# A change to a kernel

A Trainium2 kernel in Tile for eight cores. Each change is traced through the code before it is run; then its result is given, and at the end why.

## The inputs

From the reference program:

~~~python
kernel_name = 'mk_flamingo_gated_d1_seqx_r8_f2a7e4'
~~~

The reference program's inputs, by name, type and shape, before any split over the cores:

~~~text
x: bfloat16 [16, 128, 256]
ctx_512: bfloat16 [16, 128, 64]
g_xattn: bfloat16 [1]
g_ffn: bfloat16 [1]
L0_ffn_up_weight: bfloat16 [1024, 256]
L0_ffn_down_weight: bfloat16 [256, 1024]
L0_ffn_up_scale: bfloat16 [1024]
L0_ffn_down_scale: bfloat16 [256]
L0_ffn_output_scale: bfloat16 [1]
~~~

## The kernel

This version passes the check below.

~~~python
from contextlib import ExitStack
from concourse import bass, mybir
from concourse.libnrt import get_dma_mask_from_physical
from concourse.libnrt import logical_to_physical_core_id
F32 = mybir.dt.float32
BF16 = mybir.dt.bfloat16
I32 = mybir.dt.int32
AX = mybir.AxisListType
ALU = mybir.AluOpType
ACTF = mybir.ActivationFunctionType
ET = mybir.EngineType
EPS = 1e-5
TINY = 2.0**-126
XS, US, CS = 2.0**70, 2.0**106, 2.0**76
KMAX = 196.0
def input_shard_spec():
    m = ("core_a", "core_b", "hbm")
    return {"x": (m, None, None), "ctx_512": (m, None, None)}
def kernel(tc, ins, outs):
    nc = tc.nc
    out = outs[0]
    x, ctx = ins["x"], ins["ctx_512"]
    V, S, T, P = nc.vector, nc.scalar, nc.tensor, nc.gpsimd
    with ExitStack() as es:
        sb = es.enter_context(tc.sbuf_pool(name="sb", bufs=1))
        wk = es.enter_context(tc.sbuf_pool(name="wk", bufs=2))
        ps_s = es.enter_context(tc.psum_pool(name="ps_s", bufs=2))
        ps_o = es.enter_context(tc.psum_pool(name="ps_o", bufs=2))
        ps_m = es.enter_context(tc.psum_pool(name="ps_m", bufs=2))
        xs = sb.tile([128, 2, 256], BF16, name="xs")
        cs = sb.tile([128, 2, 64], BF16, name="cs")
        upn = sb.tile([128, 8, 256], BF16, name="upn")
        dnn = sb.tile([128, 2, 1024], BF16, name="dnn")
        us = sb.tile([128, 8], BF16, name="us")
        dsb = sb.tile([128, 256], BF16, name="dsb")
        gs = sb.tile([128, 3], BF16, name="gs")
        ident = sb.tile([128, 128], BF16, name="ident")
        eps = sb.tile([128, 1], F32, name="eps")
        mhalf = sb.tile([128, 1], F32, name="mhalf")
        z = sb.tile([128, 2, 288], BF16, name="z")
        v9 = sb.tile([128, 2, 8, 9], BF16, name="v9")
        km = sb.tile([128, 2, 2, 4, 128], BF16, name="km")
        qt = sb.tile([128, 2, 2, 128], BF16, name="qt")
        upt = sb.tile([128, 2, 8, 128], BF16, name="upt")
        dnr = sb.tile([128, 8, 256], BF16, name="dnr")
        dnt = sb.tile([128, 8, 256], BF16, name="dnt")
        y = [sb.tile([128, 256], BF16, name=f"y{b}") for b in range(2)]
        recv = sb.tile([128, 8, 2, 256], BF16, name="recv")
        tg = sb.tile([128, 2], F32, name="tg")
        usf = sb.tile([128, 8], F32, name="usf")
        osf = sb.tile([128, 1], F32, name="osf")
        cb = sb.tile([128, 256], BF16, name="cb")
        wz = sb.tile([128, 256], BF16, name="wz")
        isd = 8.0 ** -0.5
        es.enter_context(tc.manual_schedule(engines={ET.PE, ET.Activation, ET.DVE, ET.SP}))
        nc.sync.dma_start(out=xs[:, 0, :], in_=x[0, :, :])
        S.dma_start(out=cs[:], in_=ctx[:, :, :].rearrange("b t c -> t b c"))
        S.preload_act_table_set("natural_log_exp_and_others")
        nc.sync.dma_start(out=xs[:, 1, :], in_=x[1, :, :])
        nc.sync.dma_start(out=upn[:], in_=ins["L0_ffn_up_weight"][:, :].rearrange("(p j) d -> p j d", p=128))
        nc.sync.dma_start(out=gs[:, 0:1], in_=ins["g_xattn"][:].partition_broadcast(128))
        nc.sync.dma_start(out=gs[:, 1:2], in_=ins["g_ffn"][:].partition_broadcast(128))
        nc.sync.dma_start(out=dnn[:], in_=ins["L0_ffn_down_weight"][:, :].rearrange("(c p) h -> p c h", p=128))
        nc.sync.dma_start(out=gs[:, 2:3], in_=ins["L0_ffn_output_scale"][:].partition_broadcast(128))
        nc.sync.dma_start(out=dsb[:], in_=ins["L0_ffn_down_scale"][:].partition_broadcast(128))
        nc.sync.dma_start(out=us[:], in_=ins["L0_ffn_up_scale"][:].rearrange("(p j) -> p j", p=128))
        V.memset(wz[:], 0.0)
        P.memset(ident[:], 1.0)
        P.affine_select(
            out=ident[:], in_=ident[:], compare_op=ALU.is_equal, fill=0.0, base=0,
            pattern=[[-1, 128]], channel_multiplier=1,
        )
        V.memset(z[:], 0.0)
        V.memset(v9[:], 1.0)
        V.memset(eps[:], EPS)
        V.memset(mhalf[:], -0.5)
        d = ps_s.tile([128, 512], F32, name="d", tag="s")
        def dummy(n):
            for _ in range(n):
                T.matmul(d[:, 0:256], lhsT=wz[:, 0:128], rhs=wz[:, 0:256], start=True, stop=True)
        dummy(11)
        csv = cs[:].rearrange("p b (k d) -> p b k d", k=8)
        zv = z[:, :, 24:280].rearrange("p b (k e) -> p b k e", k=8)[:, :, :, 0:8]
        ksq = sb.tile([128, 2, 64], F32, name="ksq")
        kn = sb.tile([128, 16], F32, name="kn")
        kbad = sb.tile([128, 16], F32, name="kbad")
        cnt = sb.tile([128, 1], F32, name="cnt")
        wz1 = sb.tile([128, 1], F32, name="wz1")
        V.memset(wz1[:], 1.0)
        fli = sb.tile([1, 1], I32, name="fli")
        fl = ps_o.tile([1, 1], F32, name="fl", tag="o")
        qp, st, mv, rs, xn, lv = [[None, None] for _ in range(6)]
        kp = {}
        def ln1_stats(b):
            st[b] = wk.tile([128, 6], F32, name="st", tag="st")
            V.bn_stats(st[b][:], xs[:, b, :])
        def ln1_aggr(b):
            mv[b] = wk.tile([128, 2], F32, name="mv", tag="mv")
            V.bn_aggr(mv[b][:], st[b][:])
        def ln1_ln(b):
            lv[b] = wk.tile([128, 1], F32, name="lnv", tag="lnv")
            S.activation(lv[b][:], mv[b][:, 1:2], ACTF.Ln, bias=eps[:])
        def ln1_exp(b):
            rs[b] = wk.tile([128, 1], F32, name="rst", tag="rst")
            S.activation(rs[b][:], lv[b][:], ACTF.Exp, scale=-0.5)
        def ln1_xn(b):
            xn[b] = wk.tile([128, 256], BF16, name="xn", tag="xn")
            V.tensor_scalar(xn[b][:], xs[:, b, :], mv[b][:, 0:1], rs[b][:], ALU.subtract, ALU.mult)
        def k_tr(b, c, pool, tag):
            kp[b, c] = pool.tile([128, 4, 128], BF16, name="kp", tag=tag)
            for g in range(4):
                T.transpose(kp[b, c][:, g, :], z[:, b, 128 * c + 24 - 8 * g : 128 * c + 152 - 8 * g], ident[:])
        def q_tr(b, pool, tag):
            qp[b] = pool.tile([128, 2, 128], BF16, name="qp", tag=tag)
            for c in range(2):
                T.transpose(qp[b][:, c, :], xn[b][:, c * 128 : c * 128 + 128], ident[:])
        stl, ptl, o = [None] * 8, [None] * 8, {}
        def qk(n):
            b, c, pr = n // 4, n // 2 % 2, n % 2
            s = stl[n] = ps_s.tile([128, 2, 4, 128], F32, name="s", tag="s")
            for g in range(4):
                for i in range(2):
                    r0 = 32 * (2 * pr + i)
                    T.matmul(s[:, i, g, :], lhsT=km[r0 : r0 + 32, b, c, g, :], rhs=qt[r0 : r0 + 32, b, c, :], start=True, stop=True)
        def ex(n):
            ptl[n] = wk.tile([128, 2, 4, 128], BF16, name="pt", tag="pt", bufs=3)
            S.activation(ptl[n][:], stl[n][:], ACTF.Exp, scale=isd)
        def pv(n):
            b, c, pr = n // 4, n // 2 % 2, n % 2
            if b == 0 and n == 0:
                ob = ps_o.tile([128, 32, 9], F32, name="o", tag="o")
                o[0] = ob
            elif n == 4:
                o[1] = ps_o.tile([128, 512], F32, name="o", tag="o")
                o[1, 0] = o[1][:, 0:216].rearrange("p (h e) -> p h e", e=9)
            elif n == 7:
                o[1, 1] = ps_o.tile([128, 8, 9], F32, name="o", tag="o")
            ot, h0 = (o[0], 8 * n) if b == 0 else (o[1, 1], 0) if n == 7 else (o[1, 0], 8 * (n - 4))
            for i in range(2):
                for g in range(4):
                    T.matmul(ot[:, h0 + i * 4 + g, :], lhsT=ptl[n][:, i, g, :], rhs=v9[:, b, 4 * c + 2 * pr + i, :], start=True, stop=True)
        wp = {}
        def up_tr(c):
            p = wp["u", c] = ps_m.tile([128, 8, 128], BF16, name="wp", tag="m")
            for j in range(8):
                T.transpose(p[:, j, :], upn[:, j, c * 128 : c * 128 + 128], ident[:])
        def up_ev(c):
            V.tensor_scalar(upt[:, c, :, :], wp["u", c][:], TINY, -TINY, ALU.min, ALU.max)
        dv = dnn[:].rearrange("p c (h j) -> p c h j", j=8)
        def dn_tr(q):
            p = wp["d", q] = ps_m.tile([128, 4, 256], BF16, name="wp", tag="m")
            for j4 in range(4):
                for c in range(2):
                    T.transpose(p[:, j4, c * 128 : c * 128 + 128], dv[:, c, :, q * 4 + j4], ident[:])
        def dn_ev(q):
            V.tensor_scalar(dnr[:, q * 4 : q * 4 + 4, :], wp["d", q][:], TINY, -TINY, ALU.min, ALU.max)
        def dn_sc(q):
            P.tensor_tensor(dnt[:, q * 2 : q * 2 + 2, :], dnr[:, q * 2 : q * 2 + 2, :], cb[:].unsqueeze(1).broadcast_to([128, 2, 256]), ALU.mult)
        x1, sm, t1, xc, xt, r2, hd, acc, nm = [[None, None] for _ in range(9)]
        rdt = {}
        st2 = wk.tile([128, 6], F32, name="st2")
        mv2 = wk.tile([128, 2], F32, name="mv2")
        ve = wk.tile([128, 1], F32, name="ve")
        st3 = wk.tile([128, 6], F32, name="st3")
        mv3 = wk.tile([128, 2], F32, name="mv3")
        ve3 = wk.tile([128, 1], F32, name="ve3")
        def norm(b):
            x1[b] = wk.tile([128, 256], F32, name="x1", tag="x1")
            sm[b] = wk.tile([128, 2], F32, name="sm", tag="sm")
            t1[b] = wk.tile([128, 32, 8], F32, name="t1", tag="t1")
            rd = wk.tile([128, 32], F32, name="rdf")
            V.reciprocal(rd[:], o[b][:, :, 8])
            V.tensor_tensor(t1[b][:], o[b][:, :, 0:8], rd[:].unsqueeze(2).broadcast_to([128, 32, 8]), ALU.mult)
            V.scalar_tensor_tensor(
                x1[b][:], t1[b][:].rearrange("p k d -> p (k d)"), tg[:, 0:1], xs[:, b, :], ALU.mult, ALU.add,
                accum_out=sm[b][:, 0:1],
            )
        part = ((0, 24), (24, 32))
        def norm_rd(b, c):
            if c == 0:
                x1[b] = wk.tile([128, 256], F32, name="x1", tag="x1")
                sm[b] = wk.tile([128, 2], F32, name="sm", tag="sm")
                t1[b] = wk.tile([128, 32, 8], F32, name="t1", tag="t1")
            n = part[c][1] - part[c][0]
            rdt[b, c] = wk.tile([128, n], F32, name=f"rd{c}")
            V.reciprocal(rdt[b, c][:], o[b, c][:, :, 8])
        def norm_t1(b, c):
            k0, k1 = part[c]
            V.tensor_tensor(t1[b][:, k0:k1, :], o[b, c][:, :, 0:8], rdt[b, c][:].unsqueeze(2).broadcast_to([128, k1 - k0, 8]), ALU.mult)
        def norm_x1(b, c):
            k0, k1 = part[c]
            V.scalar_tensor_tensor(
                x1[b][:, k0 * 8 : k1 * 8], t1[b][:, k0:k1, :].rearrange("p k d -> p (k d)"), tg[:, 0:1],
                xs[:, b, k0 * 8 : k1 * 8], ALU.mult, ALU.add, accum_out=sm[b][:, c : c + 1],
            )
        def center_m(b):
            nm[b] = wk.tile([128, 1], F32, name="nm", tag="nm")
            if b == 0:
                V.tensor_scalar(nm[b][:], sm[b][:, 0:1], -1.0 / 256, None, ALU.mult)
            else:
                V.tensor_scalar(nm[b][:], sm[b][:, 1:2], sm[b][:, 0:1], -1.0 / 256, ALU.add, ALU.mult)
        def center_x(b):
            xc[b] = wk.tile([128, 256], BF16, name="xc", tag="xc")
            V.tensor_scalar(xc[b][:], x1[b][:], nm[b][:], None, ALU.add)
        def x_tr(b):
            xp = wp["x", b] = ps_m.tile([128, 2, 128], BF16, name="xp", tag="m")
            for c in range(2):
                T.transpose(xp[:, c, :], xc[b][:, c * 128 : c * 128 + 128], ident[:])
        def xt_ev(b):
            xt[b] = wk.tile([128, 2, 128], BF16, name="xt", tag="xt")
            V.tensor_scalar(xt[b][:], wp["x", b][:], XS, None, ALU.mult)
        def up_mm(b, j, h):
            for c in range(2):
                T.matmul(h, lhsT=upt[:, c, j, :], rhs=xt[b][:, c, :], start=c == 0, stop=c == 1)
        def relu(b, j, h, eng):
            if eng == "V":
                V.tensor_scalar(hd[b][:, j, :], h, usf[:, j : j + 1], 0.0, ALU.mult, ALU.max)
            else:
                S.activation(hd[b][:, j, :], h, ACTF.Relu, scale=usf[:, j : j + 1])
        def dn_mm(b, j):
            if j == 0:
                acc[b] = ps_m.tile([128, 256], F32, name="a", tag="m")
            T.matmul(acc[b][:], lhsT=hd[b][:, j, :], rhs=dnt[:, j, :], start=j == 0, stop=j == 7)
        def warm(n):
            for _ in range(n):
                T.matmul(o[1][:, 256:512], lhsT=wz[:, 0:128], rhs=wz[:, 0:256], start=True, stop=True)
        def slow_softmax():
            with tc.If(flag > 0, preferred_fallthrough_block=False):
                mx = sb.tile([128, 8], F32, name="mx")
                sd = sb.tile([128, 8, 128], F32, name="sd")
                pn = sb.tile([128, 8, 128], BF16, name="pn")
                pq = sb.tile([128, 8, 128], BF16, name="pq")
                rq = sb.tile([128, 32], F32, name="rq")
                tq = sb.tile([128, 32, 8], F32, name="tq")
                xq = sb.tile([128, 256], F32, name="xq")
                sq = sb.tile([128, 6], F32, name="sq")
                mq = sb.tile([128, 2], F32, name="mq")
                r2q = sb.tile([128, 1], F32, name="r2q")
                xcq = sb.tile([128, 256], BF16, name="xcq")
                xtq = sb.tile([128, 2, 128], BF16, name="xtq")
                hq = sb.tile([128, 8, 128], BF16, name="hq")
                for b in range(2):
                    oq = ps_o.tile([128, 32, 9], F32, name="oq", tag="o")
                    for p in range(4):
                        sp = ps_s.tile([128, 2, 4, 128], F32, name="sp", tag="s")
                        for i in range(2):
                            r0 = 32 * (2 * (p % 2) + i)
                            T.matmul(sp[:, i, :, :], lhsT=qt[r0 : r0 + 32, b, p // 2, :], rhs=km[r0 : r0 + 32, b, p // 2, :, :], start=True, stop=True)
                        s8 = sp[:].rearrange("p i g t -> p (i g) t")
                        V.tensor_reduce(mx[:], s8, AX.X, ALU.max)
                        V.tensor_tensor(sd[:], s8, mx[:].unsqueeze(2).broadcast_to([128, 8, 128]), ALU.subtract)
                        S.activation(pn[:], sd[:], ACTF.Exp, scale=isd)
                        pp = ps_m.tile([128, 8, 128], BF16, name="pp", tag="m")
                        for g in range(8):
                            T.transpose(pp[:, g, :], pn[:, g, :], ident[:])
                        V.tensor_copy(pq[:], pp[:])
                        for g in range(8):
                            T.matmul(oq[:, 8 * p + g, :], lhsT=pq[:, g, :], rhs=v9[:, b, 2 * p + g // 4, :], start=True, stop=True)
                    V.reciprocal(rq[:], oq[:, :, 8])
                    V.tensor_tensor(tq[:], oq[:, :, 0:8], rq[:].unsqueeze(2).broadcast_to([128, 32, 8]), ALU.mult)
                    V.scalar_tensor_tensor(xq[:], tq[:].rearrange("p k d -> p (k d)"), tg[:, 0:1], xs[:, b, :], ALU.mult, ALU.add)
                    V.bn_stats(sq[:], xq[:])
                    V.bn_aggr(mq[:], sq[:])
                    S.activation(r2q[:], mq[:, 1:2], ACTF.Ln, bias=eps[:])
                    S.activation(r2q[:], r2q[:], ACTF.Exp, scale=-0.5)
                    V.tensor_scalar(xcq[:], xq[:], mq[:, 0:1], None, ALU.subtract)
                    xpq = ps_m.tile([128, 2, 128], BF16, name="xpq", tag="m")
                    for c in range(2):
                        T.transpose(xpq[:, c, :], xcq[:, c * 128 : c * 128 + 128], ident[:])
                    V.tensor_scalar(xtq[:], xpq[:], XS, None, ALU.mult)
                    aq = ps_m.tile([128, 256], F32, name="aq", tag="m")
                    hp = ps_s.tile([128, 8, 128], F32, name="hp", tag="s")
                    for j in range(8):
                        for c in range(2):
                            T.matmul(hp[:, j, :], lhsT=upt[:, c, j, :], rhs=xtq[:, c, :], start=c == 0, stop=c == 1)
                        V.tensor_scalar(hq[:, j, :], hp[:, j, :], usf[:, j : j + 1], 0.0, ALU.mult, ALU.max)
                    for j in range(8):
                        T.matmul(aq[:], lhsT=hq[:, j, :], rhs=dnt[:, j, :], start=j == 0, stop=j == 7)
                    V.scalar_tensor_tensor(y[b][:], aq[:], r2q[:], xq[:], ALU.mult, ALU.add)
        ln1_stats(0)
        ln1_aggr(0)
        V.tensor_copy(zv, csv)
        ln1_stats(1)
        ln1_ln(0)
        P.tensor_copy(v9[:, :, :, 0:8], csv)
        P.tensor_tensor(ksq[:], cs[:], cs[:], ALU.mult)
        k_tr(0, 0, ps_m, "m")
        dummy(2)
        ln1_exp(0)
        ln1_xn(0)
        ln1_aggr(1)
        S.copy(km[:, 0, 0, :, :], kp[0, 0][:])
        ln1_ln(1)
        ln1_exp(1)
        q_tr(0, ps_s, "s")
        k_tr(0, 1, ps_m, "m")
        V.tensor_copy(qt[:, 0, :, :], qp[0][:])
        S.copy(km[:, 0, 1, :, :], kp[0, 1][:])
        ln1_xn(1)
        qk(0)
        ex(0)
        qk(1)
        k_tr(1, 0, ps_o, "o")
        V.tensor_copy(km[:, 1, 0, :, :], kp[1, 0][:])
        V.tensor_scalar(tg[:], gs[:, 0:2], 2.0, 80.0, ALU.mult, ALU.min)
        k_tr(1, 1, ps_o, "o")
        V.tensor_copy(km[:, 1, 1, :, :], kp[1, 1][:])
        q_tr(1, ps_m, "m")
        V.tensor_copy(qt[:, 1, :, :], qp[1][:])
        V.tensor_reduce(kn[:], ksq[:].rearrange("p b (k d) -> p (b k) d", k=8), AX.X, ALU.add)
        V.tensor_scalar(kbad[:], kn[:], KMAX, None, ALU.is_gt, ALU.add, accum_out=cnt[:])
        S.activation(tg[:], tg[:], ACTF.Exp)
        ex(1)
        V.tensor_scalar(tg[:], tg[:], 1.0, None, ALU.add)
        up_tr(0)
        up_ev(0)
        V.reciprocal(tg[:], tg[:])
        qk(2)
        ex(2)
        T.matmul(fl[:], lhsT=cnt[:], rhs=wz1[:], start=True, stop=True)
        pv(0)
        up_tr(1)
        V.tensor_scalar(tg[:], tg[:], -2.0, 1.0, ALU.mult, ALU.add)
        up_ev(1)
        V.tensor_scalar(usf[:], us[:], US, None, ALU.mult)
        V.tensor_copy(fli[:], fl[:])
        P.tensor_scalar(osf[:], gs[:, 2:3], tg[:, 1:2], CS, ALU.mult, ALU.mult)
        P.tensor_tensor(cb[:], dsb[:], osf[:].broadcast_to([128, 256]), ALU.mult)
        qk(3)
        ex(3)
        pv(1)
        dn_tr(0)
        dn_ev(0)
        dn_sc(0)
        dn_sc(1)
        qk(4)
        ex(4)
        pv(2)
        pv(3)
        qk(5)
        ex(5)
        flag = nc.values_load(fli[0:1, 0:1], engines=[ET.PE, ET.Activation, ET.DVE])
        norm(0)
        dn_tr(1)
        center_m(0)
        center_x(0)
        dn_ev(1)
        dn_sc(2)
        dn_sc(3)
        qk(6)
        ex(6)
        pv(4)
        warm(2)
        qk(7)
        ex(7)
        x_tr(0)
        pv(5)
        xt_ev(0)
        pv(6)
        hd[0] = wk.tile([128, 8, 128], BF16, name="hd", tag="hd")
        h = [ps_m.tile([128, 4, 128], F32, name="h", tag="m") for _ in range(2)]
        for j in range(4):
            up_mm(0, j, h[0][:, j % 4, :])
        pv(7)
        for j in range(4, 8):
            up_mm(0, j, h[1][:, j % 4, :])
        for j in range(8):
            relu(0, j, h[j // 4][:, j % 4, :], "S")
        d = ps_s.tile([128, 512], F32, name="d", tag="s")
        dummy(2)
        V.bn_stats(st2[:], x1[0][:])
        norm_rd(1, 0)
        V.bn_aggr(mv2[:], st2[:])
        norm_t1(1, 0)
        V.tensor_scalar(ve[:], mv2[:, 1:2], EPS, None, ALU.add)
        r2[0] = wk.tile([128, 1], F32, name="r2", tag="r2")
        P.tensor_tensor(r2[0][:], ve[:], mhalf[:], ALU.pow)
        norm_x1(1, 0)
        norm_rd(1, 1)
        norm_t1(1, 1)
        norm_x1(1, 1)
        center_m(1)
        center_x(1)
        for j in range(5):
            dn_mm(0, j)
        x_tr(1)
        for j in range(5, 8):
            dn_mm(0, j)
        xt_ev(1)
        V.bn_stats(st3[:], x1[1][:])
        V.bn_aggr(mv3[:], st3[:])
        t2 = wk.tile([128, 256], F32, name="t2", tag="t2")
        S.activation(t2[:], acc[0][:], ACTF.Copy, scale=r2[0][:])
        P.tensor_tensor(y[0][:], t2[:], x1[0][:], ALU.add)
        hd[1] = wk.tile([128, 8, 128], BF16, name="hd", tag="hd")
        hh = [ps_s.tile([128, 2, 128], F32, name="h", tag="s") for _ in range(2)] + [ps_o.tile([128, 2, 128], F32, name="h", tag="o") for _ in range(2)]
        for p in range(4):
            for j in (2 * p, 2 * p + 1):
                up_mm(1, j, hh[p][:, j % 2, :])
            for j in (2 * p, 2 * p + 1):
                relu(1, j, hh[p][:, j % 2, :], "VS"[p % 2])
            if p == 0:
                V.tensor_scalar(ve3[:], mv3[:, 1:2], EPS, None, ALU.add)
                r2[1] = wk.tile([128, 1], F32, name="r2", tag="r2")
                P.tensor_tensor(r2[1][:], ve3[:], mhalf[:], ALU.pow)
        for j in range(8):
            dn_mm(1, j)
        V.scalar_tensor_tensor(y[1][:], acc[1][:], r2[1][:], x1[1][:], ALU.mult, ALU.add)
        slow_softmax()
        ov = out[:, :, :].rearrange("(r b) s d -> s r b d", b=2)
        nc.sync.dma_start(out=ov[:, 0, 0, :], in_=y[0][:])
        nc.sync.dma_start(out=ov[:, 0, 1, :], in_=y[1][:])
        with tc.collective(replica_groups=[list(range(8))], shared_outs=[recv[:]], sems=2) as cc:
            for arm in tc.SwitchCoreId([ET.Pool, ET.SP], n=128):
                me = arm.logical % 8
                chip0 = arm.logical - me
                root = logical_to_physical_core_id(chip0)
                if me == 0:
                    cc.wait_entry_barrier(synchronizes=[])
                    for b in range(2):
                        n = sum(bin(get_dma_mask_from_physical(logical_to_physical_core_id(chip0 + r), int(arm))).count("1") for r in range(1, 8))
                        cc.wait_inc(cc.sems[b], n, acquire=[recv[:, :, b, :]])
                        nc.sync.dma_start(out=ov[:, 1:8, b, :], in_=recv[:, 1:8, b, :])
                else:
                    mask = get_dma_mask_from_physical(int(arm), root)
                    for b in range(2):
                        cc.remote_dma(
                            recv[:, me, b, :], y[b][:], remote_sem=cc.sems[b],
                            pid=root % 8, routing_id=arm.pa.rid, dma_engine_mask=mask,
                        )
~~~

## The check

Each version is built for the chip and then run in the instruction-level simulator with its race detector on. The run must end, and the outputs must be finite and agree with the reference within bounds. A version can fail by a data race, a semaphore race, a deadlock, NaN or inf, wrong values, a read of memory that it has not written, or a refusal by the build. The simulator fills memory that was never written with NaN and refuses most reads of bytes that still belong to an earlier tile. Tile gives a tile its slot at its first write; tiles of one tag take their slots in the order in which the code first writes them, while other ready work may be reordered; a deadlock over slots is found when the kernel is built.

## Change 1, to the kernel above

~~~diff
--- before.py
+++ after.py
@@ -88,7 +88,6 @@
         wz1 = sb.tile([128, 1], F32, name="wz1")
         V.memset(wz1[:], 1.0)
         fli = sb.tile([1, 1], I32, name="fli")
-        fl = ps_o.tile([1, 1], F32, name="fl", tag="o")
         qp, st, mv, rs, xn, lv = [[None, None] for _ in range(6)]
         kp = {}
         def ln1_stats(b):
@@ -203,7 +202,7 @@
             xc[b] = wk.tile([128, 256], BF16, name="xc", tag="xc")
             V.tensor_scalar(xc[b][:], x1[b][:], nm[b][:], None, ALU.add)
         def x_tr(b):
-            xp = wp["x", b] = ps_m.tile([128, 2, 128], BF16, name="xp", tag="m")
+            xp = wp["x", b] = (ps_o if b else ps_m).tile([128, 2, 128], BF16, name="xp", tag="om"[1 - b])
             for c in range(2):
                 T.transpose(xp[:, c, :], xc[b][:, c * 128 : c * 128 + 128], ident[:])
         def xt_ev(b):
@@ -307,8 +306,6 @@
         V.tensor_copy(km[:, 1, 1, :, :], kp[1, 1][:])
         q_tr(1, ps_m, "m")
         V.tensor_copy(qt[:, 1, :, :], qp[1][:])
-        V.tensor_reduce(kn[:], ksq[:].rearrange("p b (k d) -> p (b k) d", k=8), AX.X, ALU.add)
-        V.tensor_scalar(kbad[:], kn[:], KMAX, None, ALU.is_gt, ALU.add, accum_out=cnt[:])
         S.activation(tg[:], tg[:], ACTF.Exp)
         ex(1)
         V.tensor_scalar(tg[:], tg[:], 1.0, None, ALU.add)
@@ -317,13 +314,11 @@
         V.reciprocal(tg[:], tg[:])
         qk(2)
         ex(2)
-        T.matmul(fl[:], lhsT=cnt[:], rhs=wz1[:], start=True, stop=True)
         pv(0)
         up_tr(1)
         V.tensor_scalar(tg[:], tg[:], -2.0, 1.0, ALU.mult, ALU.add)
         up_ev(1)
         V.tensor_scalar(usf[:], us[:], US, None, ALU.mult)
-        V.tensor_copy(fli[:], fl[:])
         P.tensor_scalar(osf[:], gs[:, 2:3], tg[:, 1:2], CS, ALU.mult, ALU.mult)
         P.tensor_tensor(cb[:], dsb[:], osf[:].broadcast_to([128, 256]), ALU.mult)
         qk(3)
@@ -339,12 +334,13 @@
         pv(3)
         qk(5)
         ex(5)
-        flag = nc.values_load(fli[0:1, 0:1], engines=[ET.PE, ET.Activation, ET.DVE])
         norm(0)
         dn_tr(1)
         center_m(0)
         center_x(0)
+        V.tensor_reduce(kn[:], ksq[:].rearrange("p b (k d) -> p (b k) d", k=8), AX.X, ALU.add)
         dn_ev(1)
+        V.tensor_scalar(kbad[:], kn[:], KMAX, None, ALU.is_gt, ALU.add, accum_out=cnt[:])
         dn_sc(2)
         dn_sc(3)
         qk(6)
@@ -367,38 +363,45 @@
         for j in range(8):
             relu(0, j, h[j // 4][:, j % 4, :], "S")
         d = ps_s.tile([128, 512], F32, name="d", tag="s")
+        T.matmul(d[0:1, 511:512], lhsT=cnt[:], rhs=wz1[:], start=True, stop=True)
         dummy(2)
-        V.bn_stats(st2[:], x1[0][:])
+        P.tensor_copy(fli[:], d[0:1, 511:512])
         norm_rd(1, 0)
-        V.bn_aggr(mv2[:], st2[:])
         norm_t1(1, 0)
-        V.tensor_scalar(ve[:], mv2[:, 1:2], EPS, None, ALU.add)
-        r2[0] = wk.tile([128, 1], F32, name="r2", tag="r2")
-        P.tensor_tensor(r2[0][:], ve[:], mhalf[:], ALU.pow)
         norm_x1(1, 0)
         norm_rd(1, 1)
         norm_t1(1, 1)
         norm_x1(1, 1)
         center_m(1)
         center_x(1)
-        for j in range(5):
+        for j in range(4):
             dn_mm(0, j)
         x_tr(1)
-        for j in range(5, 8):
+        for j in range(4, 6):
             dn_mm(0, j)
+        V.bn_stats(st2[:], x1[0][:])
         xt_ev(1)
+        V.bn_aggr(mv2[:], st2[:])
+        V.tensor_scalar(ve[:], mv2[:, 1:2], EPS, None, ALU.add)
+        r2[0] = wk.tile([128, 1], F32, name="r2", tag="r2")
+        P.tensor_tensor(r2[0][:], ve[:], mhalf[:], ALU.pow)
         V.bn_stats(st3[:], x1[1][:])
         V.bn_aggr(mv3[:], st3[:])
-        t2 = wk.tile([128, 256], F32, name="t2", tag="t2")
-        S.activation(t2[:], acc[0][:], ACTF.Copy, scale=r2[0][:])
-        P.tensor_tensor(y[0][:], t2[:], x1[0][:], ALU.add)
+        flag = nc.values_load(fli[0:1, 0:1], engines=[ET.PE, ET.Activation, ET.DVE])
         hd[1] = wk.tile([128, 8, 128], BF16, name="hd", tag="hd")
         hh = [ps_s.tile([128, 2, 128], F32, name="h", tag="s") for _ in range(2)] + [ps_o.tile([128, 2, 128], F32, name="h", tag="o") for _ in range(2)]
         for p in range(4):
             for j in (2 * p, 2 * p + 1):
                 up_mm(1, j, hh[p][:, j % 2, :])
+            if p == 1:
+                for j in range(6, 8):
+                    dn_mm(0, j)
+                t2 = wk.tile([128, 256], F32, name="t2", tag="t2")
             for j in (2 * p, 2 * p + 1):
                 relu(1, j, hh[p][:, j % 2, :], "VS"[p % 2])
+            if p == 1:
+                S.activation(t2[:], acc[0][:], ACTF.Copy, scale=r2[0][:])
+                P.tensor_tensor(y[0][:], t2[:], x1[0][:], ALU.add)
             if p == 0:
                 V.tensor_scalar(ve3[:], mv3[:, 1:2], EPS, None, ALU.add)
                 r2[1] = wk.tile([128, 1], F32, name="r2", tag="r2")
~~~

### Trace

1. The diff, in order.
   - `fl`, a [1,1] F32 tile of `ps_o` tag "o", is removed.
   - `x_tr` takes tag "m" of `ps_m` for b=0 and tag "o" of `ps_o` for b=1: `"om"[1 - b]` is "m" at b=0 and "o" at b=1.
   - The DVE pair that makes `kn`, `kbad` and `cnt` moves from after `q_tr(1)` to either side of `dn_ev(1)`.
   - The PE matmul into `fl` and `V.tensor_copy(fli[:], fl[:])` are removed.
   - `values_load` moves from after `ex(5)` to after the `mv3` aggregation.
   - A PE matmul writes `d[0:1, 511:512]` from `cnt` and `wz1`, and `P.tensor_copy(fli[:], d[0:1, 511:512])` follows `dummy(2)`.
   - `bn_stats(st2)`, `mv2`, `ve` and the `r2[0]` power move later, around `xt_ev(1)`.
   - `dn_mm(0, j)` is split 0..3, 4..5 and 6..7, the last pair inside trip p=1.
   - `t2` and `y[0]` move to trip p=1, after its relus.

2. Tag "o" (two slots). First writes run: kp(1,0), kp(1,1), o[0], o[1], o[1,1], xp(1), hh[2], hh[3]. Can xp(1) wait on something behind it? It needs the slot of o[1], whose last accessors are `warm(2)`, the `pv` matmuls and the `norm_rd(1,0)`/`norm_t1(1,0)` reads. On DVE those precede `center_x(1)`, which feeds `x_tr(1)`. On PE they are earlier too. hh[2] needs o[1,1], read last by `norm_t1(1,1)`, also ahead. hh[3] needs xp(1), read by `xt_ev(1)`, which DVE reaches before any b=1 relu. No cycle closes here.

3. Tag "m" (two slots). The tail is xp(0), h[0], h[1], acc[0], acc[1]. acc[0] takes h[0]'s slot after its four ACT relus. acc[1] takes h[1]'s, released by the relus for j=4..7, and those are issued on ACT before anything that needs acc[1]. The xp(1) tile that sat between them has moved to "o". This order runs through.

4. The split of acc[0]. j=0..3, then 4, 5, then 6, 7 in trip p=1. `start=j == 0` comes at j=0, `stop` at j=7. Between them PE writes xp(1) in tag "o", hh[0] and hh[1] in tag "s"; all are other banks. Does any `start` clear acc[0]'s bits? The Trainium skill's PSUM page limits the cleared zero region to the bank holding the output and the written quadrants, so it does not. The `t2` read follows j=7 and is semaphore-ordered by Tile. ACT order in p=1 is two relus, then `t2`; the relus need only the up_mm pair of p=1, and `t2` needs dn_mm j=7 and `r2[0]`. Both are issued earlier on PE and DVE/Pool.

5. Moved statistics. `st2`, `mv2`, `ve` are written in order on DVE before the pow on Pool; `x1[0]` was finished by `norm(0)`. `r2[0]` is assigned before `t2` names it. `x1` has two slots in `wk`, so `x1[1]` does not displace `x1[0]`. Closed by the two buffers.

6. The count. `ksq` comes from the Pool multiply; `kn` from the reduce, `cnt` from `accum_out` before `qk(6)`. `wz1` is memset early. The matmul into `d[0:1, 511:512]` contracts 128 partitions with M=1, N=1: one fp32 in column 511, bytes 2044..2047 of the bank. `dummy(2)` then writes `d[:, 0:256]`, bytes 0..1023. Does its `start=True` wipe column 511? `start` clears bits, not data, so the count stays readable. `dummy` sees the new `d`, because `d` is rebound in the same enclosing scope. Values are intact.

7. The reader of that count: `P.tensor_copy(fli[:], d[0:1, 511:512])`. `P` is bound by `V, S, T, P = nc.vector, nc.scalar, nc.tensor, nc.gpsimd`, so the engine is fixed as GpSimd; it is not an engine-agnostic copy. `d` is `ps_s.tile([128, 512], F32, ...)`, and `ps_s` comes from `tc.psum_pool`. The source operand is therefore PSUM. Is another binding possible? `d` is rebound two lines above, still from `ps_s`; `P` is never rebound (the local `p` is lower case). The Trainium skill's PSUM page states that GpSimd cannot touch PSUM at all, with no read port, and that any GpSimd operation with a PSUM operand is refused by the back end's verifier. The base version did this copy with `V`, which may read PSUM.

8. Do the kernel's other Pool instructions show that such an operand is handled? The memset and `affine_select` use `ident`; the copies use `v9` and `cs`; the multiplies use `ksq`, `cs`, `gs`, `tg`, `dnr`, `dnt`, `cb`, `dsb`, `osf`; the pow uses `ve`, `ve3`, `mhalf` and `r2`; the `y[0]` add uses `y[0]`, `t2` and `x1[0]`; the sends use `y` and `recv`. Every one is an SBUF tile; `t2` is an ACT evacuation of `acc[0]` made before Pool touches it. The new copy is the only Pool access to PSUM.

9. The remaining place: `values_load` reads `fli` on PE, ACT and DVE after the copy, and `flag` is bound before `slow_softmax()` uses it. The wait on Pool is a data dependency that needs `cnt`, `wz1`, the matmul, the two dummies in the same bank and the slot of `d`, all ahead of the copy, so no cycle. `hh` tiles in "s": the new `d` is released once the dummies and the copy are done. Nothing here fails on its own.

10. Weighing: slots, accumulation, moved reads and the flag's ordering all close. The one fault is a PSUM operand on GpSimd, certain on every schedule because it is a property of the instruction itself, and met before any simulation. The forecast is that the build refuses the kernel at `P.tensor_copy(fli[:], d[0:1, 511:512])`.

Verdict before the run: the build refuses it (chance of passing: 3 in 100).

### Result

The version was refused by the build.

~~~text
ValueError: I-494 (InstTensorCopy): ins[0], tensor 'd_490', is in PSUM, which the Pool engine (nc.gpsimd) cannot read or write, and the compiler refuses it. Issue this instruction on nc.vector or nc.scalar, or give it a tensor in SBUF
~~~

## Why change 1 failed

Another version passed the same check. Against the failing version:

~~~diff
--- before.py
+++ after.py
@@ -360,12 +360,14 @@
         pv(7)
         for j in range(4, 8):
             up_mm(0, j, h[1][:, j % 4, :])
-        for j in range(8):
+        for j in range(3):
             relu(0, j, h[j // 4][:, j % 4, :], "S")
         d = ps_s.tile([128, 512], F32, name="d", tag="s")
         T.matmul(d[0:1, 511:512], lhsT=cnt[:], rhs=wz1[:], start=True, stop=True)
         dummy(2)
-        P.tensor_copy(fli[:], d[0:1, 511:512])
+        S.copy(fli[:], d[0:1, 511:512])
+        for j in range(3, 8):
+            relu(0, j, h[j // 4][:, j % 4, :], "S")
         norm_rd(1, 0)
         norm_t1(1, 0)
         norm_x1(1, 0)
~~~

The new line `P.tensor_copy(fli[:], d[0:1, 511:512])` names GpSimd, because `V, S, T, P = nc.vector, nc.scalar, nc.tensor, nc.gpsimd`. Its source `d` is `ps_s.tile([128, 512], F32, name="d", tag="s")`, and `ps_s` is a `tc.psum_pool`. The copy therefore has a PSUM input on the Pool engine. The build stops at I-494, ins[0], tensor 'd_490', and names that pair itself.

The rule that decides the case stands in the message, and the Trainium skill's PSUM page agrees: GpSimd has no PSUM read port, and an operation there with a PSUM operand is refused. In the kernel before the change the same job was `V.tensor_copy(fli[:], fl[:])`, on VectorE, which may read PSUM.

In the repair, `S.copy(fli[:], d[0:1, 511:512])` moves the copy to ScalarE, which may read PSUM. That line alone removes the illegal operand, so it cures the fault rather than silencing the check. Splitting the b=0 relus into `range(3)` and `range(3, 8)` only places the copy earlier in ScalarE's order; that the split is not needed for legality follows from the code (not run).

On a chip. The build refuses this version, so no program exists and nothing reaches a chip.

The trace in hindsight. The forecast was right, and for the real cause. Step 7 decided it by binding `P` to GpSimd and `d` to `ps_s`; step 8 showed that no other Pool instruction has a PSUM operand. One count in step 7 is false: "`d` is rebound two lines above". The rebinding stands three lines above the copy, with the `T.matmul` into `d[0:1, 511:512]` and `dummy(2)` between them. The finding does not depend on it. The lists in steps 2 and 3 also end too early: `slow_softmax` still writes `oq` in tag "o" and `pp`, `xpq` and `aq` in tag "m" after the tiles named there, which does not touch the finding either. The refused build does not test steps 2 to 6 or 9. The passing version keeps the tag order, the split of `acc[0]` and the column at 511, so its pass supports those closings under the check. No step rested on left-out lines.

To carry over. When a change moves a copy to another engine or gives it a new source tile, resolve the engine alias and the pool of every operand: a GpSimd instruction may not name a PSUM tile.
